# Expert tiles of 256 slots in the routed mixture stage, with Relu and Square done in two halves per tile

A Trainium2 kernel in raw Bass, reviewed for correctness before it was run.

## The reference

~~~python
import numpy as np
import jax
import jax.numpy as jnp
def _softmax(x, axis=-1):
    return jax.nn.softmax(x, axis=axis)
def _gelu(x):
    return jax.nn.gelu(x, approximate=True)
def _silu(x):
    return jax.nn.silu(x)
def _sigmoid(x):
    return jax.nn.sigmoid(x)
def _layernorm(x, axis=-1, eps=1e-05):
    m = jnp.mean(x, axis=axis, keepdims=True)
    v = jnp.var(x, axis=axis, keepdims=True)
    return (x - m) / jnp.sqrt(v + eps)
def _scatter_add(tgt, idx, src, axis=0):
    return tgt.at[idx].add(src)
def _segment_sum(src, seg, n):
    return jax.ops.segment_sum(src, seg, n)
kernel_name = 'mk_seq_postln_d1_jaxref_r8_d7ed37'
def setup_inputs(seed: int=0):
    np.random.seed(seed)
    _w = jnp.asarray
    def _L0_attn_setup():
        import jax, jax.numpy as jnp
        from jax import lax
        import numpy as np
        D_MODEL = 128
        K = 32
        K_Q = 4
        N_ANCHOR = 4
        N_DECAY = K - N_ANCHOR
        M = 8
        KS = 4
        H = D_MODEL // K
        N_REP = K // K_Q
        DIM_K = D_MODEL
        DIM_DECAY = K
        DIM_Q = K_Q * H * M * 2
        TOTAL = DIM_K + DIM_DECAY + DIM_Q
        B, L = (2, 256)
        key = jax.random.key(seed)
        ks = jax.random.split(key, 8)
        x = jax.random.normal(ks[0], (B, L, D_MODEL), jnp.float32)
        W_in = jax.random.normal(ks[1], (D_MODEL, TOTAL), jnp.float32) * D_MODEL ** (-0.5)
        conv_k = jax.random.normal(ks[2], (KS, 1, DIM_K + DIM_DECAY), jnp.float32) * 0.3
        grid = np.linspace(-np.pi / 3, np.pi / 3, M)
        theta = jnp.asarray(np.tile(grid.reshape(1, 1, 1, 1, M), (1, 1, K, H, 1)), jnp.float32)
        decay_slopes = jnp.log(jnp.exp(jnp.asarray(np.geomspace(0.001, 0.1, N_DECAY), jnp.float32)) - 1.0)
        anchor_slopes = jnp.log(jnp.exp(jnp.asarray(np.geomspace(0.01, 0.1, N_ANCHOR), jnp.float32)) - 1.0)
        score_scale = jnp.ones((K,), jnp.float32)
        lim = float(np.sqrt(6.0 / (H + H)))
        W_re = jax.random.uniform(ks[3], (H, H), jnp.float32, -lim, lim)
        W_im = jax.random.uniform(ks[4], (H, H), jnp.float32, -lim, lim)
        norm_scale = jnp.ones((2 * H,), jnp.float32)
        W_out = jax.random.normal(ks[5], (D_MODEL, D_MODEL), jnp.float32) * D_MODEL ** (-0.5)
        return dict(x=x, W_in=W_in, conv_k=conv_k, theta=theta, decay_slopes=decay_slopes, anchor_slopes=anchor_slopes, score_scale=score_scale, W_re=W_re, W_im=W_im, norm_scale=norm_scale, W_out=W_out)
    _L0_attn_in = _L0_attn_setup()
    def _L0_ffn_setup():
        import jax, jax.numpy as jnp
        import numpy as np
        TOP_K = 2
        def _mlp(x, w_fc, w_proj):
            return jnp.square(jax.nn.relu(x @ w_fc.T)) @ w_proj.T
        key = jax.random.key(seed)
        ks = jax.random.split(key, 6)
        B, S, D, E = (4, 256, 128, 8)
        d_ff = 4 * D
        x = jax.random.normal(ks[0], (B, S, D), dtype=jnp.float32)
        router_w = jax.random.normal(ks[1], (E, D), dtype=jnp.float32) * 0.02
        w_fc = jax.random.normal(ks[2], (E, d_ff, D), dtype=jnp.float32) * 0.02
        w_proj = jax.random.normal(ks[3], (E, D, d_ff), dtype=jnp.float32) * 0.02
        shared_fc = jax.random.normal(ks[4], (d_ff, D), dtype=jnp.float32) * 0.02
        shared_proj = jax.random.normal(ks[5], (D, d_ff), dtype=jnp.float32) * 0.02
        return {'x': x, 'router_w': router_w, 'w_fc': w_fc, 'w_proj': w_proj, 'shared_fc': shared_fc, 'shared_proj': shared_proj}
    _L0_ffn_in = _L0_ffn_setup()
    _d = {'L0_attn_x': _L0_attn_in['x'], 'L0_attn_W_in': _L0_attn_in['W_in'], 'L0_attn_conv_k': _L0_attn_in['conv_k'], 'L0_attn_theta': _L0_attn_in['theta'], 'L0_attn_decay_slopes': _L0_attn_in['decay_slopes'], 'L0_attn_anchor_slopes': _L0_attn_in['anchor_slopes'], 'L0_attn_score_scale': _L0_attn_in['score_scale'], 'L0_attn_W_re': _L0_attn_in['W_re'], 'L0_attn_W_im': _L0_attn_in['W_im'], 'L0_attn_norm_scale': _L0_attn_in['norm_scale'], 'L0_attn_W_out': _L0_attn_in['W_out'], 'L0_ffn_router_w': _L0_ffn_in['router_w'], 'L0_ffn_w_fc': _L0_ffn_in['w_fc'], 'L0_ffn_w_proj': _L0_ffn_in['w_proj'], 'L0_ffn_shared_fc': _L0_ffn_in['shared_fc'], 'L0_ffn_shared_proj': _L0_ffn_in['shared_proj']}
    _x0 = _d['L0_attn_x']
    _d['L0_attn_x'] = jax.random.normal(jax.random.fold_in(jax.random.key(seed), 1), (4, 1024, 128), dtype=_x0.dtype)
    del _x0
    return _d
def reference(L0_attn_x, L0_attn_W_in, L0_attn_conv_k, L0_attn_theta, L0_attn_decay_slopes, L0_attn_anchor_slopes, L0_attn_score_scale, L0_attn_W_re, L0_attn_W_im, L0_attn_norm_scale, L0_attn_W_out, L0_ffn_router_w, L0_ffn_w_fc, L0_ffn_w_proj, L0_ffn_shared_fc, L0_ffn_shared_proj):
    def _L0_attn_ref(x, W_in, conv_k, theta, decay_slopes, anchor_slopes, score_scale, W_re, W_im, norm_scale, W_out):
        import jax, jax.numpy as jnp
        from jax import lax
        import numpy as np
        D_MODEL = 128
        K = 32
        K_Q = 4
        N_ANCHOR = 4
        N_DECAY = K - N_ANCHOR
        M = 8
        KS = 4
        H = D_MODEL // K
        N_REP = K // K_Q
        DIM_K = D_MODEL
        DIM_DECAY = K
        DIM_Q = K_Q * H * M * 2
        TOTAL = DIM_K + DIM_DECAY + DIM_Q
        B, L = (2, 256)
        b, l, _ = x.shape
        z = x @ W_in
        z_mem = z[..., :DIM_K + DIM_DECAY]
        q_raw = z[..., DIM_K + DIM_DECAY:]
        zp = jnp.pad(z_mem, ((0, 0), (KS - 1, 0), (0, 0)))
        z_mem = lax.conv_general_dilated(zp, conv_k, window_strides=(1,), padding='VALID', dimension_numbers=('NWC', 'WIO', 'NWC'), feature_group_count=DIM_K + DIM_DECAY)
        k_val = z_mem[..., :DIM_K].reshape(b, l, K, H)
        s_raw = z_mem[..., -K:].reshape(b, l, K, 1)
        q = q_raw.reshape(b, l, K_Q, H, M, 2)
        q_re, q_im = (q[..., 0], q[..., 1])
        pos = jnp.arange(l, dtype=jnp.float32)
        slopes_d = jax.nn.softplus(decay_slopes).reshape(1, 1, N_DECAY, 1)
        dist = jnp.maximum(jnp.float32(l - 1) - pos, 0.0)
        lw_d = -slopes_d * dist[None, :, None, None]
        slopes_a = jax.nn.softplus(anchor_slopes).reshape(1, 1, N_ANCHOR, 1)
        lw_a = -slopes_a * pos[None, :, None, None]
        log_tw = jnp.concatenate([lw_d, lw_a], axis=2)
        log_p = jnp.clip(score_scale[None, None, :, None] * s_raw, -20.0, 20.0)
        p_w = jnp.exp(log_p + log_tw)
        phi = k_val[..., None] * theta
        re_k = jnp.cos(phi)
        im_k = jnp.sin(phi)
        den = jnp.cumsum(p_w[..., 0], axis=1)
        pwb = p_w[..., None]
        num_re = jnp.cumsum(pwb * re_k, axis=1)
        num_im = jnp.cumsum(pwb * im_k, axis=1)
        inv = lax.rsqrt(jnp.maximum(den, 0.0001))
        inv = (inv * inv)[..., None, None]
        s_re = (num_re * inv).reshape(b, l, K_Q, N_REP, H, M)
        s_im = (num_im * inv).reshape(b, l, K_Q, N_REP, H, M)
        qr = q_re.reshape(b, l, K_Q, 1, H, M)
        qi = q_im.reshape(b, l, K_Q, 1, H, M)
        out_re = jnp.sum(s_re * qr + s_im * qi, axis=-1).reshape(b, l, K, H)
        out_im = jnp.sum(s_im * qr - s_re * qi, axis=-1).reshape(b, l, K, H)
        y_re = out_re * norm_scale[:H] * jnp.diagonal(W_re)
        y_im = out_im * norm_scale[H:] * jnp.diagonal(W_im)
        y = jax.nn.silu((y_re + y_im).reshape(b, l, DIM_K))
        return y @ W_out
    def _L0_ffn_ref(x, router_w, w_fc, w_proj, shared_fc, shared_proj):
        import jax, jax.numpy as jnp
        import numpy as np
        TOP_K = 2
        def _mlp(x, w_fc, w_proj):
            return jnp.square(jax.nn.relu(x @ w_fc.T)) @ w_proj.T
        B, S, D = x.shape
        E = router_w.shape[0]
        T = B * S
        flat = x.reshape(T, D)
        logits = flat @ router_w.T
        probs = jax.nn.softmax(logits.astype(jnp.float32), axis=-1)
        topk_p, topk_i = jax.lax.top_k(probs, TOP_K)
        topk_w = (topk_p / jnp.maximum(topk_p.sum(-1, keepdims=True), 1e-09)).astype(flat.dtype)
        combine = jnp.zeros((T, E), dtype=flat.dtype)
        combine = combine.at[jnp.arange(T)[:, None], topk_i].add(topk_w)
        out = jnp.zeros_like(flat)
        for e in range(E):
            out = out + _mlp(flat, w_fc[e], w_proj[e]) * combine[:, e:e + 1]
        out = out + _mlp(flat, shared_fc, shared_proj)
        return out.reshape(B, S, D)
    x = L0_attn_x
    x = _layernorm(x + _L0_attn_ref(x, L0_attn_W_in, L0_attn_conv_k, L0_attn_theta, L0_attn_decay_slopes, L0_attn_anchor_slopes, L0_attn_score_scale, L0_attn_W_re, L0_attn_W_im, L0_attn_norm_scale, L0_attn_W_out), axis=-1)
    x = _layernorm(x + _L0_ffn_ref(x, L0_ffn_router_w, L0_ffn_w_fc, L0_ffn_w_proj, L0_ffn_shared_fc, L0_ffn_shared_proj), axis=-1)
    return x
_drawn_inputs = setup_inputs
def setup_inputs(seed=0):
    import zlib
    import numpy as np
    out = dict(_drawn_inputs(seed))
    spreads = {'L0_attn_score_scale': (1.0, 0.6), 'L0_attn_norm_scale': (1.0, 0.2)}
    factors = {'L0_attn_anchor_slopes': 35.712,
     'L0_ffn_router_w': 3.247,
     'L0_ffn_w_fc': 3.095,
     'L0_ffn_w_proj': 2.816}
    for name, (base, spread) in spreads.items():
        noise = np.random.default_rng([zlib.crc32(name.encode()), seed]).standard_normal(out[name].shape)
        drawn = base * np.exp(spread * noise) if base else spread * noise
        out[name] = jnp.asarray(drawn.astype(out[name].dtype))
    for name, factor in factors.items():
        out[name] = (out[name] * factor).astype(out[name].dtype)
    return out
~~~

## The kernel before

This version passed the check below.

Parts that the change does not touch are left out, as marked.

~~~python
from contextlib import ExitStack
import concourse.bass as bass
from concourse import mybir
ALU = mybir.AluOpType
ACT = mybir.ActivationFunctionType
AX = mybir.AxisListType
F32 = mybir.dt.float32
F32R = mybir.dt.float32r
I32 = mybir.dt.int32
U32 = mybir.dt.uint32
P = 128
D = 128
B, L = 4, 1024
TPB = L // P
NT = B * TPB
K, H, M, KQ = 32, 4, 8, 4
REP = K // KQ
KH = K * H
HM = H * M
NF = KH * M
TAPS = 4
HALO = TAPS - 1
E, FF = 8, 512
FC = FF // P
NE = E + 1
GT = 4
NG = NT // GT
NTOK = B * L
ROWS = 128
TILES = (2 * NTOK + E * (ROWS - 1)) // ROWS
SLOTS = TILES * ROWS // P
ROUND = 12582912.0
TURN = 6.283185
HALF_PI = 1.5707963267948966
EPS = 1e-5
def build(nc, x, W_in, conv_k, theta, decay_slopes, anchor_slopes, score_scale, W_re, W_im,
          norm_scale, W_out, router_w, w_fc, w_proj, shared_fc, shared_proj, tables, out):
    ctx = ExitStack()
    def sb(name, shape, dt=F32, c=ctx):
        return c.enter_context(nc.sbuf_tensor(name, shape, dt))
    def ps(name, shape, c):
        return c.enter_context(nc.psum_tensor(name, shape, F32))
    with ctx:
        x_tok = sb("x_tok", [P, NT + 1, D])
        xT = sb("xT", [P, 2, B, HALO + L + P], F32R)
        y_all = sb("y_all", [P, NT, KH])
        p_tok = sb("p_tok", [P, TPB, B, K])
        inv_den = sb("inv_den", [P, TPB, B, K])
        ident = sb("ident", [P, P])
        tri = sb("tri", [P, P])
        wconv = sb("wconv", [P, 2, TAPS, KH], F32R)
        wq = sb("wq", [P, 2, 2 * KQ * HM], F32R)
        thblk = sb("thblk", [P, 2, NF], F32R)
        w_out = sb("w_out", [P, D])
        routerT = sb("routerT", [P, E])
        half_pi = sb("half_pi", [P, 1])
        rows = sb("rows", [P, P + NT])
        x1_dram = nc.dram_tensor("x1_scratch", (NTOK, D), F32, kind="Internal").ap()
        pick_dram = nc.dram_tensor("pick_scratch", (2 * NTOK, D), F32, kind="Internal").ap()
        setup(nc, x, W_in, conv_k, theta, decay_slopes, anchor_slopes, score_scale, W_re, W_im,
              norm_scale, W_out, router_w, tables, x_tok, xT, p_tok, inv_den, ident, tri, wconv, wq,
              thblk, w_out, routerT, half_pi, rows)
        memory(nc, xT, y_all, p_tok, inv_den, tri, wconv, wq, thblk, half_pi)
        mixture(nc, x_tok, y_all, ident, tri, rows, w_out, routerT, w_fc, w_proj, shared_fc, shared_proj,
                x1_dram, pick_dram, out)
def setup(nc, x, W_in, conv_k, theta, decay_slopes, anchor_slopes, score_scale, W_re, W_im,
          norm_scale, W_out, router_w, tables, x_tok, xT, p_tok, inv_den, ident, tri, wconv, wq,
          thblk, w_out, routerT, half_pi, rows):
    with ExitStack() as c:
        def sb(name, shape, dt=F32):
            return c.enter_context(nc.sbuf_tensor("setup_" + name, shape, dt))
        def ps(name, shape):
            return c.enter_context(nc.psum_tensor("setup_" + name, shape, F32))
        def sem(name):
            return c.enter_context(nc.semaphore("setup_" + name))
        TOTAL = KH + K + 2 * KQ * HM
        w_in = sb("w_in", [P, TOTAL])
        taps_row = sb("taps_row", [P, TAPS, KH])
        theta_k = sb("theta_k", [P, M])
        slope_raw = sb("slope_raw", [P, 1])
        score = sb("score", [P, 1])
        taps_s = sb("taps_s", [P, TAPS])
        dist = sb("dist", [P, L])
        diag = sb("diag", [P, 2, H])
        norm = sb("norm", [P, 2, H])
        coef = sb("coef", [P, 2, H])
        r_w = sb("r_w", [E, D])
        ones = sb("ones", [P, P])
        wconv_f = sb("wconv_f", [P, TAPS, KH])
# ... lines 90 to 127 left out
        N_SMALL = 3 * B + B + 2 + 2 + 3
# ... lines 129 to 308 left out
def memory(nc, xT, y_all, p_tok, inv_den, tri, wconv, wq, thblk, half_pi):
    with ExitStack() as c:
        def sb(name, shape, dt=F32):
            return c.enter_context(nc.sbuf_tensor("memory_" + name, shape, dt))
        def ps(name, shape):
            return c.enter_context(nc.psum_tensor("memory_" + name, shape, F32))
        def sem(name):
            return c.enter_context(nc.semaphore("memory_" + name))
# ... lines 317 to 326 left out
        last_rows = sb("last_rows", [P, B, 2 * NF])
        ph = ps("ph", [P, NF])
        nsum = ps("nsum", [P, 2 * NF])
        pk = ps("pk", [P, P])
# ... lines 331 to 360 left out
        def _(pe):
# ... lines 362 to 373 left out
            def phases(step, b, lead=False):
# ... lines 375 to 384 left out
                for h in range(2):
                    for n, (a, w) in enumerate(((0, 0), (1, 0), (0, 1))):
                        last = nc.tensor.matmul(ph[:, h * 512:(h + 1) * 512], k_st[:, s, a, :],
                                                thblk[:, w, h * 512:(h + 1) * 512], start=(n == 0), stop=(n == 2))
                last.then_inc(ph_done, 1)
            def sums(step, b, first):
# ... lines 391 to 394 left out
                for h in range(2):
                    if not (first and b == 0):
                        pe.wait_ge(prod_done, 2 * i - 1 + h)
                        pe.wait_ge(rows_kept, 2 * i - 1 + h)
# ... lines 399 to 408 left out
            def body(step, first, last):
                for b in range(B):
                    if not (last and b + 2 >= B):
                        phases(*ahead(step, b, 2))
                    if not (last and b + 3 >= B):
                        values(*ahead(step, b, 3))
                    sums(step, b, first)
            steps(pe, front, body)
        @block.scalar
        def _(act):
# ... lines 419 to 424 left out
            def rounding(step, b, lead=False):
                i, s = B * step + b, b % 2
                act.wait_ge(ph_done, i + 1)
                if not lead:
                    act.wait_ge(frac_done, i - 1)
                nc.scalar.activation(rounded[:, s, :], ph[:], ACT.Copy, bias=ROUND).then_inc(rnd_done, 1)
                act.wait_ge(q_done, i + 1)
                if not (lead or isinstance(step, int) and step == 0):
                    act.wait_ge(prod_done, 2 * i - 6)
                nc.scalar.copy(query[:, b, :], pq[:]).then_inc(q_kept, 1)
# ... lines 435 to 460 left out
            def body(step, first, last):
                for b in range(B):
                    if not (last and b + 2 >= B):
                        rounding(*ahead(step, b, 2))
                    if not (last and b + 3 >= B):
                        k_part(*ahead(step, b, 3))
                    if not (last and b + 2 >= B):
                        sine(*ahead(step, b, 2))
                    rows(step, b, 0, first)
                    if not (last and b + 2 >= B):
                        cosine(*ahead(step, b, 2))
                    rows(step, b, 1, first)
            steps(act, front, body)
        @block.vector
        def _(dve):
# ... lines 476 to 486 left out
            def fraction(step, b, lead=False):
                i, s = B * step + b, b % 2
                dve.wait_ge(rnd_done, i + 1)
                if not lead:
                    dve.wait_ge(feat_done, i - 1)
                nc.vector.scalar_tensor_tensor(frac[:, s, :], rounded[:, s, :], -ROUND, ph[:],
                                               ALU.add, ALU.subtract).then_inc(frac_done, 1)
            def read_out(step, b, first):
                i, s = B * step + b, b % 2
                dve.wait_ge(q_kept, i + 1)
                if not (first and b == 0):
                    dve.wait_ge(red_done, i)
                for h in range(2):
# ... lines 500 to 505 left out
                dve.wait_ge(prod_done, 2 * i + 2)
                if not (first and b == 0):
                    dve.wait_ge(y_done, i)
                nc.vector.tensor_reduce(y_raw[:], prod[:].rearrange("p h (c m) -> p c h m", m=M), AX.XY, ALU.add
# ... lines 510 to 522 left out
            def body(step, first, last):
                for b in range(B):
                    if not (last and b + 2 >= B):
                        fraction(*ahead(step, b, 2))
                    if not (last and b + 3 >= B):
                        x_part(*ahead(step, b, 3))
                        k_part(*ahead(step, b, 3))
# ... lines 530 to 555 left out
def mixture(nc, x_tok, y_all, ident, tri, rows, w_out, routerT, w_fc, w_proj, shared_fc, shared_proj,
            x1_dram, pick_dram, out):
    with ExitStack() as ctx:
        w1 = ctx.enter_context(nc.sbuf_tensor("w1", [P, 2, NE, FF], F32R))
        w2 = ctx.enter_context(nc.sbuf_tensor("w2", [P, NE, FC, D], F32))
        logits = ctx.enter_context(nc.sbuf_tensor("logits", [P, NT, E], F32))
        weight = ctx.enter_context(nc.sbuf_tensor("weight", [P, 2, NT], F32))
        take = ctx.enter_context(nc.sbuf_tensor("take", [P, SLOTS + ROWS // P], U32))
        put = ctx.enter_context(nc.sbuf_tensor("put", [P, SLOTS], U32))
        expert = ctx.enter_context(nc.sbuf_tensor("expert", [1, TILES], I32))
# ... lines 566 to 570 left out
def project(nc, x_tok, y_all, ident, w_out, routerT, w_fc, w_proj, shared_fc, shared_proj, w1, w2,
            logits, x1_dram):
    with ExitStack() as c:
        def sb(name, shape, dt=F32):
            return c.enter_context(nc.sbuf_tensor("project_" + name, shape, dt))
        def ps(name, shape):
            return c.enter_context(nc.psum_tensor("project_" + name, shape, F32))
        def sem(name):
            return c.enter_context(nc.semaphore("project_" + name))
        w_nat = sb("w_nat", [P, 2, 2, FC, D])
        sy = sb("sy", [P, GT * KH])
        syT = sb("syT", [P, GT, P])
# ... lines 583 to 590 left out
        xs = sb("xs", [P, 2, 2, GT * P], F32R)
        rel = sb("rel", [P, FC, GT * P])
        hid = sb("hid", [P, FC, GT * P])
        pw = [ps(f"pw{m}", [P, 512]) for m in range(2)]
        pa = ps("pa", [P, 512])
# ... lines 596 to 619 left out
        log_kept = sem("log_kept")
        up_done = sem("up_done")
        rel_done = sem("rel_done")
        hid_done = sem("hid_done")
        hid_act = sem("hid_act")
        down_done = sem("down_done")
        acc_done = sem("acc_done")
        stored = [sem(f"stored{i}") for i in range(2)]
# ... lines 628 to 657 left out
        def _(pe):
            def turn(n, s, arrived, first=False):
                pe.wait_ge(w_in[s], arrived)
                for m in range(2):
                    if not first:
                        if m == 0:
                            pe.wait_ge(w_low, n)
                        else:
                            pe.wait_ge(w_kept, 2 * n)
                    for q in range(FC):
                        last = nc.tensor.transpose(pw[m][:, q * P:(q + 1) * P], w_nat[:, s, m, q, :], ident[:])
                    last.then_inc(turned, 1)
            def turn_y(g):
                pe.wait_ge(sy_ready, g + 1)
                if not (isinstance(g, int) and g == 0):
                    pe.wait_ge(res_done, g)
                for t in range(GT):
# ... lines 675 to 686 left out
            def route_x(g):
                pe.wait_ge(xnT_kept, g + 1)
                if not (isinstance(g, int) and g == 0):
                    pe.wait_ge(log_kept, g)
                for t in range(GT):
                    last = nc.tensor.matmul(pl[:, t * E:(t + 1) * E], xnT[:, t, :], routerT[:], start=True, stop=True)
                last.then_inc(log_done, 1)
            def up(g, s, q, first):
                if q == 0:
                    pe.wait_ge(xs_done, g + 1)
                if not (first and q < 2):
                    pe.wait_ge(rel_done, g * FC + q - 1)
                for m, (a, w) in enumerate(((0, 0), (1, 0), (0, 1))):
                    last = nc.tensor.matmul(phid[q % 2][:], w1[:, w, E, q * P:(q + 1) * P], xs[:, s, a, :],
                                            start=(m == 0), stop=(m == 2))
                last.then_inc(up_done, 1)
            def down(g, first):
                pe.wait_ge(hid_done, (g + 1) * (FC - 1))
                pe.wait_ge(hid_act, g + 1)
                if not first:
                    pe.wait_ge(acc_done, g)
                for t in range(GT):
                    for q in range(FC):
                        last = nc.tensor.matmul(pout[:, t * D:(t + 1) * D], hid[:, q, t * P:(t + 1) * P],
                                                w2[:, E, q, :], start=(q == 0), stop=(q == FC - 1))
                last.then_inc(down_done, 1)
            def front():
                turn(0, 1, 32, True)
# ... lines 715 to 720 left out
            def body(g, s, left):
                for q in range(FC):
                    up(g, s, q, isinstance(g, int) and g == 0)
                if left > 1:
                    turn_y(g + 2)
# ... lines 726 to 730 left out
                if left:
                    route_x(g + 1)
                down(g, isinstance(g, int) and g == 0)
            groups(pe, front, body)
        @block.scalar
        def _(act):
# ... lines 737 to 753 left out
            def relu(g, q, first):
                act.wait_ge(up_done, g * FC + q + 1)
                if q == 0 and not first:
                    act.wait_ge(down_done, g)
                nc.scalar.activation(rel[:, q, :], phid[q % 2][:], ACT.Relu).then_inc(rel_done, 1)
            def square(g):
                act.wait_ge(rel_done, g * FC + FC)
                nc.scalar.activation(hid[:, FC - 1, :], rel[:, FC - 1, :], ACT.Square).then_inc(hid_act, 1)
            def silu(n):
                v = y_all[:, n * GT:(n + 1) * GT, :]
# ... lines 764 to 775 left out
            def body(g, s, left):
                for q in range(FC):
                    relu(g, q, isinstance(g, int) and g == 0)
                if left > 1:
                    keep_y(g + 2)
# ... lines 781 to 788 left out
        def _(pool):
            def body(g, s, left):
                for q in range(FC - 1):
                    pool.wait_ge(rel_done, g * FC + q + 1)
                    nc.gpsimd.tensor_tensor(hid[:, q, :], rel[:, q, :], rel[:, q, :], ALU.mult
                                            ).then_inc(hid_done, 1)
            groups(pool, lambda: None, body)
        @block.vector
        def _(dve):
# ... lines 798 to 803 left out
            def take_y(g, first):
                if first:
                    dve.wait_ge(silu_done, 1)
                else:
                    dve.wait_ge(silu_done, 2 if isinstance(g, int) and g == 1 else NG)
                    dve.wait_ge(yT_done, g)
                nc.vector.tensor_copy(sy[:], y_all[:, bass.ds(g * GT, GT), :].rearrange("p t c -> p (t c)")
# ... lines 811 to 830 left out
            def normalise(g, s):
                dve.wait_ge(rstd_done, g + 1)
                if not (isinstance(g, int) and g < 2):
                    dve.wait_ge(stored[s], 8 * (g - s))
                    dve.wait_ge(acc_done, g - 1)
# ... lines 836 to 862 left out
            def body(g, s, left):
# ... lines 864 to 872 left out
                if left > 1:
                    invert(g + 2)
                dve.wait_ge(down_done, g + 1)
                nc.vector.tensor_tensor(y_all[:, bass.ds(g * GT, GT), :].rearrange("p t c -> p (t c)"), pout[:],
                                        xn[:, s].rearrange("p t c -> p (t c)"), ALU.add).then_inc(acc_done, 1)
# ... lines 878 to 880 left out
def route(nc, logits, tri, rows, weight, take, put, expert):
    TP = 8
    TURNS = 2 * NT // TP
    COLS = SLOTS + SLOTS % 2
    MOST = NTOK // ROWS
    with ExitStack() as c:
        def sb(name, shape, dt=F32):
            return c.enter_context(nc.sbuf_tensor("route_" + name, shape, dt))
        def ps(name, shape):
            return c.enter_context(nc.psum_tensor("route_" + name, shape, F32))
        def sem(name):
            return c.enter_context(nc.semaphore("route_" + name))
# ... lines 893 to 943 left out
        def _(pe):
# ... lines 945 to 948 left out
            def body(n, s, first, last):
                pe.wait_ge(hotA, n + 1)
                pe.wait_ge(hotB, n + 1)
                for u in range(TP):
                    end = nc.tensor.matmul(plist[:], oneA[:, s, u, :], oneB[:, s, u, :], start=(first and u == 0),
                                           stop=(last and u == TP - 1))
                end.then_inc(listed, 1)
            body(0, 0, True, False)
# ... lines 957 to 975 left out
        def _(dve):
# ... lines 977 to 988 left out
            nc.vector.memset(keep[:, :, 0:1], 0.0)
            nc.vector.tensor_scalar(steps[:], iota[:, 0:MOST], float(ROWS), None, ALU.mult)
            link(nc.vector.tensor_reduce(mx[:, 0], logits[:], AX.X, ALU.max))
            nc.vector.tensor_tensor(tmp[:], logits[:], over_e(mx[:, 0]), ALU.subtract).then_inc(shifted, 1)
# ... lines 993 to 1018 left out
                                         steps[:].unsqueeze(1).broadcast_to([P, E, MOST]), ALU.is_gt))
            link(nc.vector.tensor_reduce(tiles[:, 0], fills[:], AX.X, ALU.add))
            link(nc.vector.memset(tiles[:, 1], 1.0))
            link(nc.vector.tensor_tensor_scan(tiles[:, 2], tiles[:, 1], tiles[:, 0], 0.0, ALU.mult, ALU.add))
            link(nc.vector.tensor_tensor(tiles[:, 3], tiles[:, 2], tiles[:, 0], ALU.subtract))
            link(nc.vector.tensor_tensor(texp[:], iota[:, 0:TILES].unsqueeze(2).broadcast_to([P, TILES, E]),
                                         tiles[:, 2].unsqueeze(1).broadcast_to([P, TILES, E]), ALU.is_ge))
            link(nc.vector.tensor_reduce(tex[:], texp[:], AX.X, ALU.add))
            nc.vector.tensor_scalar(expert[:], tex[0:1, :], float(E - 1), None, ALU.min)
            link(nc.vector.tensor_tensor(total[:], upto[:], total[:], ALU.subtract))
            link(nc.vector.tensor_scalar(tiles[:, 3], tiles[:, 3], float(ROWS), -1.0, ALU.mult, ALU.add))
            link(nc.vector.tensor_tensor(base[:], pr[:].rearrange("p (i e) -> p i e", e=E),
                                         total[:].rearrange("p e i -> p i e"), ALU.add))
            link(nc.vector.tensor_tensor(base[:], base[:], tiles[:, 3].unsqueeze(1).broadcast_to([P, NT, E]),
                                         ALU.add))
            for r in range(2):
                link(nc.vector.tensor_tensor(tmp[:], base[:], oh[:, r], ALU.mult))
                link(nc.vector.tensor_reduce(pos[:, r], tmp[:], AX.X, ALU.add))
            link(nc.vector.tensor_scalar(hi[:], pos[:], 1.0 / P, -127.0 / 256, ALU.mult, ALU.add))
            link(nc.vector.tensor_scalar(hi[:], hi[:], ROUND, -ROUND, ALU.add, ALU.add))
            link(nc.vector.scalar_tensor_tensor(lo[:], hi[:], -float(P), pos[:], ALU.mult, ALU.add))
            lv, hv = (v[:].rearrange("p r i -> p (r i)") for v in (lo, hi))
            def body(n, s, first):
                if not first:
                    dve.wait_ge(listed, n - 1)
                nc.vector.tensor_tensor(oneA[:, s], iota.unsqueeze(1).broadcast_to([P, TP, P]),
                                        lv[:, bass.ds(n * TP, TP)].unsqueeze(2).broadcast_to([P, TP, P]), ALU.is_equal
                                        ).then_inc(hotA, 1)
                if not first:
                    dve.wait_ge(hotB, n - 1)
                nc.vector.tensor_tensor(oneH[:, s], iota[:, 0:COLS].unsqueeze(1).broadcast_to([P, TP, COLS]),
                                        hv[:, bass.ds(n * TP, TP)].unsqueeze(2).broadcast_to([P, TP, COLS]),
                                        ALU.is_equal).then_inc(hotH, 1)
            turns(dve, body)
            dve.wait_ge(listed, TURNS)
            link(nc.vector.tensor_copy(sl[:, 0], plist[:, 0:SLOTS]))
            link(nc.vector.tensor_scalar(sl[:, 1], sl[:, 0], -1.0, None, ALU.mult))
            link(nc.vector.tensor_tensor(sl[:, 1], sl[:, 1], sl[:, 0], ALU.max))
            link(nc.vector.tensor_scalar(sl[:, 1], sl[:, 1], -1.0, None, ALU.add))
            nc.vector.tensor_scalar(take[:, 0:SLOTS], sl[:, 1], 0.0, None, ALU.max)
            link(nc.vector.tensor_scalar(sl[:, 2], sl[:, 0], 0.0, float(NTOK), ALU.is_lt, ALU.mult))
            link(nc.vector.tensor_tensor(sl[:, 1], sl[:, 1], sl[:, 2], ALU.add))
            link(nc.vector.tensor_scalar(sl[:, 2], sl[:, 0], 0.0, float(4 * NTOK), ALU.is_equal, ALU.mult))
            nc.vector.tensor_tensor(put[:], sl[:, 1], sl[:, 2], ALU.add)
def routed(nc, ident, w1, w2, take, put, expert, x1_dram, pick_dram):
    HALVES = ROWS // P
    U = 4
    with ExitStack() as c:
        def sb(name, shape, dt=F32):
            return c.enter_context(nc.sbuf_tensor("routed_" + name, shape, dt))
        def ps(name, shape):
            return c.enter_context(nc.psum_tensor("routed_" + name, shape, F32))
        def sem(name):
            return c.enter_context(nc.semaphore("routed_" + name))
        take_st = sb("take_st", [P, U, HALVES], U32)
        put_st = sb("put_st", [P, U, HALVES], U32)
        xg = sb("xg", [P, U, HALVES, D])
        xs = sb("xsr", [P, 2, 2, ROWS], F32R)
        w1c = sb("w1c", [P, U, 2, FF], F32R)
        w2c = sb("w2c", [P, U, FC, D])
        rel = sb("relr", [P, 2, FC * ROWS])
        hid = sb("hidr", [P, 2, FC * ROWS])
        ob = sb("ob", [P, U, HALVES, D])
        px = [ps(f"px{i}", [P, ROWS]) for i in range(2)]
        ph = [ps(f"phr{i}", [P, FC * ROWS]) for i in range(2)]
        po = [ps(f"por{i}", [P, HALVES * D]) for i in range(2)]
        take_ready = sem("take_ready")
        put_ready = sem("put_ready")
        gather_due = sem("gather_due")
        scatter_due = sem("scatter_due")
        gathered = [sem(f"gathered{u}") for u in range(U)]
        scattered = [sem(f"scattered{u}") for u in range(U)]
        turned = sem("x_turned_r")
        x_high = sem("x_high_r")
        x_low = sem("x_low_r")
        w_ready = sem("w_ready")
        up_done = sem("up_done_r")
        rel_done = sem("rel_done_r")
        hid_done = sem("hid_done_r")
        down_done = sem("down_done_r")
        kept = sem("kept")
        block = c.enter_context(nc.Block())
        LAST = TILES // U * U if TILES % U else TILES - U
        def tiles(eng, front, body):
            front()
            for u in range(U):
                body(u, u)
            with eng.Fori(U, LAST - U + 1, U) as t:
                for u in range(U):
                    body(t + u, u)
            for u in range(TILES - LAST):
                body(LAST + u, u)
        def beyond(t, n):
            return isinstance(t, int) and t + n >= TILES
        def early(t, n):
            return isinstance(t, int) and t < n
        def passes(t, u):
            return (16 * HALVES // U) * (t - u) + 16 * HALVES
        @block.gpsimd
        def _(pool):
            def gather(t, u):
                pool.wait_ge(take_ready, t + 1)
                if not early(t, U):
                    pool.wait_ge(turned, t - U + 1)
                pool.sem_inc(gather_due, 1)
                for h in range(HALVES):
                    nc.gpsimd.indirect_dma_start(
                        out=xg[:, u, h, :], out_offset=None, in_=x1_dram,
                        in_offset=bass.IndirectOffsetOnAxis(ap=take_st[:, u, h:h + 1], axis=0)
                    ).then_inc(gathered[u], 16)
            def front():
                for t in range(U):
                    gather(t, t)
            def body(t, u):
                if not beyond(t, U):
                    gather(t + U, u)
                pool.wait_ge(kept, t + 1)
                pool.wait_ge(put_ready, t + 1)
                pool.sem_inc(scatter_due, 1)
                for h in range(HALVES):
                    nc.gpsimd.indirect_dma_start(
                        out=pick_dram, in_=ob[:, u, h, :], in_offset=None,
                        out_offset=bass.IndirectOffsetOnAxis(ap=put_st[:, u, h:h + 1], axis=0),
                        bounds_check=2 * NTOK - 1, oob_is_err=False).then_inc(scattered[u], 16)
            tiles(pool, front, body)
            for u in range(U):
                pool.wait_ge(scattered[u], 16 * HALVES * len(range(u, TILES, U)))
        @block.tensor
        def _(pe):
            def turn(t, u):
                pe.wait_ge(gathered[u], passes(t, u))
                if not early(t, 2):
                    pe.wait_ge(x_low, t - 1)
                for h in range(HALVES):
                    last = nc.tensor.transpose(px[u % 2][:, h * P:(h + 1) * P], xg[:, u, h, :], ident[:])
                last.then_inc(turned, 1)
            def up(t, u):
                s = u % 2
                pe.wait_ge(x_low, t + 1)
                pe.wait_ge(w_ready, t + 1)
                if not early(t, 2):
                    pe.wait_ge(rel_done, t - 1)
                for q in range(FC):
                    for m, (a, w) in enumerate(((0, 0), (1, 0), (0, 1))):
                        last = nc.tensor.matmul(ph[s][:, q * ROWS:(q + 1) * ROWS], w1c[:, u, w, q * P:(q + 1) * P],
                                                xs[:, s, a, :], start=(m == 0), stop=(m == 2))
                last.then_inc(up_done, 1)
            def down(t, u):
                s = u % 2
                pe.wait_ge(hid_done, t + 1)
                if not early(t, 2):
                    pe.wait_ge(kept, t - 1)
                for h in range(HALVES):
                    for q in range(FC):
                        last = nc.tensor.matmul(po[s][:, h * D:(h + 1) * D],
                                                hid[:, s, q * ROWS + h * P:q * ROWS + (h + 1) * P],
                                                w2c[:, u, q, :], start=(q == 0), stop=(q == FC - 1))
                last.then_inc(down_done, 1)
            def front():
                turn(0, 0)
                turn(1, 1)
                up(0, 0)
            def body(t, u):
                if not beyond(t, 1):
                    up(t + 1, (u + 1) % U)
                if not beyond(t, 2):
                    turn(t + 2, (u + 2) % U)
                down(t, u)
            tiles(pe, front, body)
        @block.scalar
        def _(act):
            def high(t, u):
                act.wait_ge(turned, t + 1)
                if not early(t, 2):
                    act.wait_ge(up_done, t - 1)
                nc.scalar.copy(xs[:, u % 2, 0, :], px[u % 2][:]).then_inc(x_high, 1)
            def rectified(t, u):
                act.wait_ge(up_done, t + 1)
                if not early(t, 2):
                    act.wait_ge(hid_done, t - 1)
                nc.scalar.activation(rel[:, u % 2, :], ph[u % 2][:], ACT.Relu).then_inc(rel_done, 1)
            def squared(t, u):
                act.wait_ge(rel_done, t + 1)
                if not early(t, 2):
                    act.wait_ge(down_done, t - 1)
                nc.scalar.activation(hid[:, u % 2, :], rel[:, u % 2, :], ACT.Square).then_inc(hid_done, 1)
            def front():
                high(0, 0)
                high(1, 1)
                rectified(0, 0)
                squared(0, 0)
            def body(t, u):
                if not beyond(t, 1):
                    rectified(t + 1, (u + 1) % U)
                if not beyond(t, 2):
                    high(t + 2, (u + 2) % U)
                if not beyond(t, 1):
                    squared(t + 1, (u + 1) % U)
            tiles(act, front, body)
        @block.vector
        def _(dve):
            def take_part(t, u):
                if not early(t, U):
                    dve.wait_ge(gathered[u], passes(t - U, u))
                nc.vector.tensor_copy(take_st[:, u, :], take[:, bass.ds(t * HALVES, HALVES)]).then_inc(take_ready, 1)
            def put_part(t, u):
                if not early(t, U):
                    dve.wait_ge(scattered[u], passes(t - U, u))
                nc.vector.tensor_copy(put_st[:, u, :], put[:, bass.ds(t * HALVES, HALVES)]).then_inc(put_ready, 1)
            def weights(t, u):
                e = dve.value_load(expert[0:1, bass.ds(t, 1)], min_val=0, max_val=E - 1)
                if not early(t, U):
                    dve.wait_ge(down_done, t - U + 1)
                nc.vector.tensor_copy(w1c[:, u], w1[:, :, bass.ds(e, 1), :].rearrange("p a o f -> p a (o f)").bitcast(F32))
                nc.vector.tensor_copy(w2c[:, u], w2[:, bass.ds(e, 1)].rearrange("p o c d -> p (o c) d")
                                      ).then_inc(w_ready, 1)
            def low(t, u):
                dve.wait_ge(x_high, t + 1)
                nc.vector.tensor_tensor(xs[:, u % 2, 1, :], px[u % 2][:], xs[:, u % 2, 0, :].bitcast(F32), ALU.subtract
                                        ).then_inc(x_low, 1)
            def front():
                for t in range(4):
                    take_part(t, t)
                put_part(0, 0)
                for t in range(2):
                    weights(t, t)
                    low(t, t)
                weights(2, 2)
            def body(t, u):
                if not beyond(t, 4):
                    take_part(t + 4, u)
                if not beyond(t, 3):
                    weights(t + 3, (u + 3) % U)
                if not beyond(t, 2):
                    low(t + 2, (u + 2) % U)
                dve.wait_ge(down_done, t + 1)
                if not early(t, U):
                    dve.wait_ge(scattered[u], passes(t - U, u))
                nc.vector.tensor_copy(ob[:, u].rearrange("p h d -> p (h d)"), po[u % 2][:]).then_inc(kept, 1)
                if not beyond(t, 1):
                    put_part(t + 1, (u + 1) % U)
            tiles(dve, front, body)
def finish(nc, y_all, weight, pick_dram, out):
    with ExitStack() as c:
        def sb(name, shape, dt=F32):
            return c.enter_context(nc.sbuf_tensor("finish_" + name, shape, dt))
        def sem(name):
            return c.enter_context(nc.semaphore("finish_" + name))
# ... lines 1267 to 1292 left out
        def groups(eng, front, body):
# ... lines 1294 to 1300 left out
            body(NG - 1, 1)
        def early(g, n):
            return isinstance(g, int) and g < n
        @block.sync
        def _(sp):
            ov = out.rearrange("b (j p) d -> (b j) p d", p=P)
            def load(g, s):
                if not early(g, 2):
                    sp.wait_ge(one_scaled, g - 1)
                    sp.wait_ge(two_done, g - 1)
# ... lines 1311 to 1329 left out
        def _(pool):
            def body(g, s):
                pool.wait_ge(picked[s], 16 * (g - s) + 32)
                if not early(g, 2):
                    pool.wait_ge(res_done, g - 1)
                wv = weight[:, 0, bass.ds(g * GT, GT)].unsqueeze(2).broadcast_to([P, GT, D])
# ... lines 1336 to 1341 left out
        def _(act):
            def second(g, s):
                act.wait_ge(picked[s], 16 * (g - s) + 32)
                if not early(g, 2):
                    act.wait_ge(res_done, g - 1)
                for t in range(GT):
# ... lines 1348 to 1352 left out
            def normalise(g, s):
                act.wait_ge(shift_done, g + 1)
                if not early(g, 2):
                    act.wait_ge(stored[s], 8 * (g - s))
                for t in range(GT - 1):
# ... lines 1358 to 1364 left out
            def body(g, s):
                root(g, s)
                if not (isinstance(g, int) and g >= NG - 2):
                    second(g + 2, s)
                normalise(g, s)
            groups(act, front, body)
        @block.vector
        def _(dve):
            nc.vector.memset(eps[:], EPS).then_inc(eps_set, 1)
            def add(g, s):
                dve.wait_ge(one_done, g + 1)
                dve.wait_ge(two_done, g + 1)
                if not early(g, 2):
                    dve.wait_ge(xo_done, g - 1)
                    dve.wait_ge(xo_part, g - 1)
# ... lines 1380 to 1390 left out
            def invert(g, s):
# ... lines 1392 to 1394 left out
                nc.vector.scalar_tensor_tensor(shift[:, s], mv[:, s, :, 0], -1.0, rstd[:, s], ALU.mult, ALU.mult
                                               ).then_inc(shift_done, 1)
                if not early(g, 2):
                    dve.wait_ge(stored[s], 8 * (g - s))
                t = GT - 1
# ... lines 1400 to 1404 left out
            def body(g, s):
                more = not (isinstance(g, int) and g == NG - 1)
                if more:
                    add(g + 1, 1 - s)
# ... lines 1409 to 1412 left out
INS = ["L0_attn_x", "L0_attn_W_in", "L0_attn_conv_k", "L0_attn_theta", "L0_attn_decay_slopes",
# ... lines 1414 to 1416 left out
def kernel(**inputs):
# ... lines 1418 to 1431 left out
    args = [nc.dram_tensor(n, a.shape, mb.dt.float32, kind="ExternalInput").ap() for n, a in arrays.items()]
    out = nc.dram_tensor("out", (B, L, D), mb.dt.float32, kind="ExternalOutput").ap()
# ... lines 1434 to 1437 left out
~~~

## The change

The routed stage now handles 256 slots per expert tile instead of 128, so there are fewer tiles and each expert weight copy serves twice as many tokens. Each tile is gathered and scattered in two halves of 128 rows. The hidden layer of a tile now fills two PSUM banks, so the up projection, Relu and Square hand over bank by bank: `up_done`, `rel_done` and `hid_done` count two per tile. `rel` keeps one slot per half, and `hid` stays double-buffered by tile.

~~~diff
--- before.py
+++ after.py
@@ -25,9 +25,9 @@
 NE = E + 1
 GT = 4
 NG = NT // GT
 NTOK = B * L
-ROWS = 128
+ROWS = 256
 TILES = (2 * NTOK + E * (ROWS - 1)) // ROWS
 SLOTS = TILES * ROWS // P
 ROUND = 12582912.0
 TURN = 6.283185
@@ -1075,9 +1075,9 @@
         xg = sb("xg", [P, U, HALVES, D])
         xs = sb("xsr", [P, 2, 2, ROWS], F32R)
         w1c = sb("w1c", [P, U, 2, FF], F32R)
         w2c = sb("w2c", [P, U, FC, D])
-        rel = sb("relr", [P, 2, FC * ROWS])
+        rel = sb("relr", [P, 2, 2 * ROWS])
         hid = sb("hidr", [P, 2, FC * ROWS])
         ob = sb("ob", [P, U, HALVES, D])
         px = [ps(f"px{i}", [P, ROWS]) for i in range(2)]
         ph = [ps(f"phr{i}", [P, FC * ROWS]) for i in range(2)]
@@ -1155,18 +1155,19 @@
             def up(t, u):
                 s = u % 2
                 pe.wait_ge(x_low, t + 1)
                 pe.wait_ge(w_ready, t + 1)
-                if not early(t, 2):
-                    pe.wait_ge(rel_done, t - 1)
                 for q in range(FC):
+                    if q % 2 == 0 and not early(t, 2):
+                        pe.wait_ge(rel_done, 2 * (t - 2) + q // 2 + 1)
                     for m, (a, w) in enumerate(((0, 0), (1, 0), (0, 1))):
                         last = nc.tensor.matmul(ph[s][:, q * ROWS:(q + 1) * ROWS], w1c[:, u, w, q * P:(q + 1) * P],
                                                 xs[:, s, a, :], start=(m == 0), stop=(m == 2))
-                last.then_inc(up_done, 1)
+                    if q % 2:
+                        last.then_inc(up_done, 1)
             def down(t, u):
                 s = u % 2
-                pe.wait_ge(hid_done, t + 1)
+                pe.wait_ge(hid_done, 2 * t + 2)
                 if not early(t, 2):
                     pe.wait_ge(kept, t - 1)
                 for h in range(HALVES):
                     for q in range(FC):
@@ -1189,20 +1190,26 @@
         def _(act):
             def high(t, u):
                 act.wait_ge(turned, t + 1)
                 if not early(t, 2):
-                    act.wait_ge(up_done, t - 1)
+                    act.wait_ge(up_done, 2 * (t - 2) + 2)
                 nc.scalar.copy(xs[:, u % 2, 0, :], px[u % 2][:]).then_inc(x_high, 1)
             def rectified(t, u):
-                act.wait_ge(up_done, t + 1)
-                if not early(t, 2):
-                    act.wait_ge(hid_done, t - 1)
-                nc.scalar.activation(rel[:, u % 2, :], ph[u % 2][:], ACT.Relu).then_inc(rel_done, 1)
+                s = u % 2
+                for h in range(2):
+                    o = h * 2 * ROWS
+                    act.wait_ge(up_done, 2 * t + h + 1)
+                    if not early(t, 1):
+                        act.wait_ge(hid_done, 2 * t + h - 1)
+                    nc.scalar.activation(rel[:, h, :], ph[s][:, o:o + 2 * ROWS], ACT.Relu).then_inc(rel_done, 1)
             def squared(t, u):
-                act.wait_ge(rel_done, t + 1)
-                if not early(t, 2):
-                    act.wait_ge(down_done, t - 1)
-                nc.scalar.activation(hid[:, u % 2, :], rel[:, u % 2, :], ACT.Square).then_inc(hid_done, 1)
+                s = u % 2
+                for h in range(2):
+                    o = h * 2 * ROWS
+                    act.wait_ge(rel_done, 2 * t + h + 1)
+                    if h == 0 and not early(t, 2):
+                        act.wait_ge(down_done, t - 1)
+                    nc.scalar.activation(hid[:, s, o:o + 2 * ROWS], rel[:, h, :], ACT.Square).then_inc(hid_done, 1)
             def front():
                 high(0, 0)
                 high(1, 1)
                 rectified(0, 0)
~~~

## The check

The check is the build for the chip, then a run in the instruction-level simulator with its race detector on. The run must end, and the outputs must be finite and agree with the reference within bounds. The ways it can end:

A. it passes
B. a data race: two accesses to the same memory (SBUF, PSUM or DRAM) that nothing orders, a PSUM bank conflict among them
C. a semaphore race: a wait that different increments can meet, or an increment or clear that is not ordered with a wait and can change what the wait sees
D. deadlock or hang: instructions wait on each other for ever, whether the build finds the cycle, the simulator stops, or the run times out
E. NaN or inf turns up in an output or on the way
F. wrong values: finite, but they differ from the reference by more than the check allows
G. a read of memory that was never written or still holds another tile's data, or an access out of bounds
H. the build refuses the kernel: no space, an operand or instruction that the hardware rules do not allow, or a check of the builder such as low-precision accumulation
I. the chip stops the program with an error

## The review, before the run

**Sizes.** `TILES` = (8192 + 2040)//256 = 39, `SLOTS` = 78 and `HALVES` = 2. The worst sum of per-expert ceilings is also 39. 39 % 4 = 3, as 71 % 4 was, so the loop shape is unchanged. `LAST` is 36: static bodies 0–3, eight trips with t = 4…32, then a tail of 36–38. That is 39 bodies.

**Over-run of the loop.** At body 35, `beyond` is false for a register value, so `take_part` and `gather` run for tile 39. It reads `take` columns 78–79, and `SLOTS + ROWS // P` gives 80 columns. The fill of those two columns is not shown; the old version needed its one spare column in the same way. No wait on `gathered` covers this last gather, but that was equally true of tile 71.

**Routing.** `MOST` = 16 covers 4096 tokens. Tile starts are multiplied by `ROWS`. The highest slot is 9983, so `hi` ≤ 77 < `COLS` = 78. Tile t owns columns 2t and 2t+1, which matches `bass.ds(t * HALVES, HALVES)`. An empty slot puts to 16383 and is dropped by the bounds check.

**DMA counts.** `passes` = 8(t−u)+32, and t−u is a multiple of 4, so it counts 32 per use: two DMAs of 16. Both halves must land. The next gather on that semaphore follows `turned` and `take_ready`. The next scatter follows `put_part`, which waits for the previous one.

**PSUM.** `px` is 1 KiB, `ph` 4 KiB and `po` 1 KiB, two of each. Rounded to banks that is 2+4+2 = 8, exactly full. No other PSUM tensor is visibly open then. Half h of `ph` is 512 fp32, one whole bank. Each 256-column matmul stays inside a bank. A later group's start clears bits only, and the earlier group in that bank is already complete.

**`ph` reuse.** up(t) waits for `2 * (t - 2) + q // 2 + 1` at q = 0 and q = 2. rectified(t−2, h) raises `rel_done` to 2(t−2)+h+1. These are equal, so PE never enters a bank that ScalarE is still reading.

**`rel` reuse.** rectified(t, h) waits for `hid_done` ≥ 2t+h−1, and squared(t−1, h) raises it to 2(t−1)+h+1, the same value. `early(t, 1)` exempts tile 0 only. In body 0, tile 1 needs 1 and 2, which front's squared(0) supplies.

**`hid`.** squared(t) waits for `down_done` ≥ t−1, so down(t−2) has finished. down(t) waits for 2t+2, both halves. Offset `h * 2 * ROWS` holds q = 2h and 2h+1, as `q * ROWS + h * P` expects.

**`xs` and `px`.** high(t) waits for `up_done` ≥ 2t−2, all of up(t−2). low(t) writes its part after `x_high`, so it inherits that order. turn(t) waits for low(t−2).

**`po`, `ob`, weights.** These still use `kept`, `scattered` and `down_done`, which remain one per tile (`scattered` through `passes`).

**Deadlock.** PE runs up(t+1), turn(t+2), down(t). ScalarE runs rectified(t+1), high(t+2), squared(t+1). up(t+1) needs rectified(t−1); squared(t+1) needs down(t−1); down(t) needs squared(t). Each lies in an earlier body. VectorE supplies weights(t+1) and low(t+1) before up(t+1) needs them. There is no cycle.

**SBUF.** The outer tensors take about 95.0 KB, the mixture tensors 57.4 KB and the routed tensors 49.2 KB. That is about 201.6 thousand bytes per partition. The Trainium skill's SBUF page gives about 208 KiB (212,992) usable, so it fits with some 11 KB spare.

**Numerics.** The products and sums over features are as before, only with more columns.

The least trusted place is memory: PSUM exactly full and SBUF close to its limit. The hidden fill of `take`'s spare columns comes next.

A 87%, B 3%, C 1%, D 2%, E 1%, F 1%, G 2%, H 3%, I 0%.

Forecast: A

## The result

The version passed the check.

## Which parts matter

Each of these was run through the same check:

- the change without its part at lines 1159 to 1162 (from `if not early(t, 2):`) of the kernel before: passed the check
- the change without its part at lines 1165 to 1168 (from `last.then_inc(up_done, 1)`) of the kernel before: failed with a data race ("RaceCondition: Single-core race (core 0) / READ(routed_hidr) without proper synchronization with prior op WRITE(routed_hidr) which is Activation instruction #389, but this READ is only synchronized with Activation instructions through #388. / Prior Instruction I-3892 : ACT Activation wait:S[routed_rel_done_r]>=2 out=[dt.float32@routed_hidr_set+512:[[2048, 128], [1, 512]]] in=[dt.float32@routed_relr_set+512:[[1024, 128], [1, 512]], 0, 1, 0] func=ActivationFunctionType.Square  update:S[routed_hid_done_r]++1")
- the change without its part at lines 1193 to 1204 (from `act.wait_ge(up_done, t - 1)`) of the kernel before: was refused by the build ("AssertionError: activation free size mismatch: AP[0] has 512 elements per partition, AP[1] has 1024 elements per partition /   line 1218, in _: tiles(act, front, body) /   line 1103, in tiles: front()")

## Why

The change moves from one hand-over per tile to two. It holds because the waits that carry the order were rescaled, and because half a hidden tile is exactly one PSUM bank.

**Bank split in `ph`.** With `ROWS = 256`, two values of q give 512 fp32, which is 2 KiB. `last.then_inc(up_done, 1)` under `if q % 2:` fires after q = 1 and q = 3. `rectified(t, 0)` can therefore read the first bank while TensorE fills the second. Handing over after every q could have put reader and writer in one bank (not run).

**`hid` from ScalarE to TensorE.** `down` reads all four chunks, so it needs both squares. `pe.wait_ge(hid_done, 2 * t + 2)` asks for that. The run that kept the old `t + 1` and a single `up_done` per tile decides this. The reported write starts at element 512 of `hid` with `rel_done >= 2`. Since 2t + h + 1 = 2 with h = 1 gives t = 0, it is the second half of tile 0. The value 1 covered only the first half.

That variant would also deadlock by count had it gone on (not run). On ScalarE, `rectified(1)` stands before `high(2)` in body 0 and asks for `up_done >= 3`. With one increment per tile, the third comes from `up(2)` in TensorE's body 1. `up(2)` waits for `x_low >= 3`, which needs `high(2)`. ScalarE waits for TensorE, and TensorE for what stands behind ScalarE's wait.

**`ph` reuse.** `pe.wait_ge(rel_done, 2 * (t - 2) + q // 2 + 1)` matches the value that `rectified(t-2, h)` raises. The run with the old `t - 1` still passed, although that value is now too small on its own. The reason is in TensorE's order: `down(t-2)` comes before `up(t)` and has waited for both squares of tile t−2. Each square has waited for its Relu, which is the read of `ph`. The new wait is exact, but the order does not depend on it alone.

**`xs` reuse.** The wait in `high`, `2 * (t - 2) + 2`, looks similar. In steady state `rectified(t-1)` precedes `high(t)` on ScalarE and has already waited for `up_done` of 2t. By count that covers `up(t-2)` too (not run).

**`rel`.** The two slots are indexed by half, so each is reused every tile. `early(t, 1)` and `2 * t + h - 1` fit that: the value is what `squared(t-1, h)` raises. Leaving `early(t, 2)` would have exempted tile 1 from the wait (not run). The ScalarE functions also had to change with the buffer. With the old ones the build refused an activation of 512 elements against 1024. That run says nothing about the waits.

**Tile bookkeeping.** There are 39 tiles, with `LAST` = 36. Body 35 runs inside the register loop and prepares tile 39, reading columns 78 and 79 of `take`. `SLOTS + ROWS // P` makes 80 columns. `passes` counts 32 per use, for two DMAs of 16.

**Space.** In the routed stage SBUF comes to about 201.6 thousand bytes of about 212,800. A full-tile `rel` would add 4 KiB and still fit by count, so the half-size buffer is not forced.

The runs do not separate the two edits of the second variant, and they do not settle whether the waits between ScalarE's own instructions are needed. The addresses of the PSUM tensors and the fill of `take`'s spare columns are not printed. For those, only the pass speaks.

## On a chip

The pass does not show that ScalarE reading one bank of `ph` beside TensorE writing the next is clean on silicon. The Trainium skill's PSUM page says different banks run clean and that a shared bank and quadrant raises an error, so this rests on that page and on the bank split counted from the code, with the actual placement not shown. Whether 256 slots per tile is any faster was not shown at all.

## The review in hindsight

The forecast was right. The step that decided it is "down(t) waits for 2t+2, both halves": the variant with the old value raced on exactly the second half of `hid`, in tile 0. The bank count for `ph` and the `early(t, 1)` count for `rel` were also worked with numbers.

One reason was right but not the only one. "These are equal, so PE never enters a bank that ScalarE is still reading" credits the wait in `up`. The variant with the weaker wait passed, because `down(t-2)` earlier on TensorE already orders the reads. The review listed the queue order of `up`, `turn` and `down` for the deadlock check, but did not use it to ask which waits carry the order.

Calling SBUF "close to its limit" was fair as a caution, though its own sum left some 11 KB.

## What to carry to other kernels

When a semaphore goes from one increment per tile to several, recompute every wait on it, and start with the consumer that reads the whole tile: its old value is now met too early, in the first tile by the first part alone. Make the hand-over unit a whole PSUM bank if one engine is to read while TensorE keeps writing. Before trusting or blaming a wait, follow the engine's earlier waits in program order, since one of them may already carry the ordering, as the passing variant here shows.
